# A change to a kernel

A Trainium2 kernel in Tile. Each change is traced through the code before it is run; then its result is given, and at the end why.

## The inputs

The reference program's inputs, by name, type and shape:

~~~text
x: float32 [8, 128, 512]
itok_B_2_6: int32 [8]
itok_B_3_7: int32 [8]
itok_Bx16_0_63: int32 [8, 16]
itok_B_207_1644: int32 [8]
itok_B_0_7: int32 [8]
L0_cond_W_gate: float32 [1376, 512]
L0_cond_W_up: float32 [1376, 512]
L0_cond_W_down: float32 [512, 1376]
L0_cond_A_gate: float32 [1, 16, 16, 512]
L0_cond_B_gate: float32 [1, 16, 1376, 16]
L0_cond_A_up: float32 [1, 16, 16, 512]
L0_cond_B_up: float32 [1, 16, 1376, 16]
L0_cond_A_down: float32 [1, 16, 16, 1376]
L0_cond_B_down: float32 [1, 16, 512, 16]
L0_ffn_base_W: float32 [512, 512]
L0_ffn_router_W: float32 [8, 512]
L0_ffn_lora_A: float32 [8, 512, 16]
L0_ffn_lora_B: float32 [8, 16, 512]
L1_cond_A: float32 [8, 512, 16]
L1_cond_B: float32 [8, 16, 512]
L1_ffn_A: float32 [8, 16, 512]
L1_ffn_B: float32 [8, 512, 16]
L1_ffn_Wr: float32 [8, 512]
L1_ffn_br: float32 [8]
L2_cond_Wq: float32 [4096, 512]
L2_cond_Wk: float32 [1024, 512]
L2_cond_Wv: float32 [1024, 512]
L2_cond_Wo: float32 [512, 4096]
L2_cond_q_norm_w: float32 [128]
L2_cond_k_norm_w: float32 [128]
L2_cond_k_cache: float32 [64, 32, 8, 128]
L2_cond_v_cache: float32 [64, 32, 8, 128]
L2_ffn_W: float32 [512, 512]
L2_ffn_b: float32 [512]
L2_ffn_A: float32 [512, 32]
L2_ffn_Bmat: float32 [32, 512]
L2_ffn_LiMEs: float32 [8, 32]
L3_cond_W: float32 [512, 512]
L3_cond_Wr: float32 [8, 512]
L3_cond_A: float32 [8, 16, 512]
L3_cond_B: float32 [8, 512, 16]
L3_ffn_A_w: float32 [512, 512]
L3_ffn_B_w: float32 [512, 512]
L3_ffn_Wq_w: float32 [16, 512]
L3_ffn_keys: float32 [64, 16]
~~~

## The kernel

This version passes the check below. Parts that the changes do not touch are left out, as marked.

~~~python
import itertools
import math
from contextlib import ExitStack
from types import SimpleNamespace
import concourse.bass as bass
import concourse.tile as tile
from concourse import bass_isa, mybir
from concourse._compat import with_exitstack
F32 = mybir.dt.float32
I32 = mybir.dt.int32
AF = mybir.ActivationFunctionType
ALU = mybir.AluOpType
AX = mybir.AxisListType
PSUM = bass.MemoryType.PSUM
P = 128
NB = 8
NT = NB * P
D = 512
DC = D // P
TG = NT // 512
FF = 1376
NF = (FF + P - 1) // P
HQ, HK, HD = 32, 8, 128
L = 512
LK = L + P
NQ = 8
GK = HK // NQ
REP = HQ // HK
# ... lines 29 to 40 left out
def forward(ctx: ExitStack, tc: tile.TileContext, a: dict, out: bass.AP):
# ... lines 42 to 45 left out
    const = ctx.enter_context(tc.tile_pool(name="const", bufs=1))
# ... lines 47 to 57 left out
    st = cg.enter_context(tc.tile_pool(name="st", bufs=2))
    def gate_weights(f, by=sp, parts=(slice(0, DC),)):
# ... lines 60 to 106 left out
    def ints(name, n, where=const):
# ... lines 108 to 113 left out
    def rows(name, n, where=const):
# ... lines 115 to 144 left out
    kvrow = {
        what: const.tile([P, NQ, NB * 4], I32, tag="kvrow_" + what, name="kvrow_" + what) for what in "vk"
# ... lines 147 to 158 left out
        for what, order in (("v", "p (b c j) -> p b c j"), ("k", "p (b j c) -> p b c j")):
# ... lines 160 to 171 left out
    def load_small(dst_pool, name, shape, src, tag=None, bufs=None):
# ... lines 173 to 178 left out
    HB = NB // TG
    def experts(tag, wmr, topk, mult, bias, wB, base, yT, evac, mid_of=None, width=136):
# ... lines 181 to 186 left out
        def mids(g, bank):
            m = sm.tile([P, HB, width], F32, tag="mid", name=f"mid_{tag}_{g}")
            for j in range(HB // 2):
                ps = bank([P, 2, width], f"midp_{tag}_{g}_{j}")
                for i in range(2):
                    t0 = (g * HB + 2 * j + i) * P
# ... lines 193 to 197 left out
        def route(g):
# ... lines 199 to 209 left out
            if topk:
                by = lg if topk == "logits" else e
                n88 = [P, HB, 8, 8]
                me = by.unsqueeze(3).to_broadcast(n88)
                other = by.unsqueeze(2).to_broadcast(n88)
# ... lines 215 to 267 left out
    with c0:
        psp = c0.enter_context(tc.tile_pool(name="psp", bufs=8, space=PSUM))
# ... lines 270 to 276 left out
        idle = psp.tile([P, NT // 4], F32, tag="mm", name="idle")
        for _ in range(5):
# ... lines 279 to 287 left out
                ps = psp.tile([P, 4, P], F32, tag="mm", name=f"{name}_{q}")
# ... lines 289 to 299 left out
        def slot(j):
            return slice(j * 32, (j + 1) * 32)
        def mmq(o, lhsT, rhs, start, stop):
            pe.matmul(o, lhsT, rhs, start=start, stop=stop, skip_group_check=True)
        def bank(name):
            return psp.tile([P, 2, NT // 4], F32, tag="mm", name=name)
# ... lines 306 to 342 left out
        def token_sums(g):
            b11, b12, b21, b22 = token_blocks(g)
            t1, t2, t3, t4 = (xs[:, g, k] for k in range(4))
            for o, l, r in ((t1, b12, b11), (t2, b22, t1), (t3, b22, b12), (t4, b21, t2)):
                kept(dve.tensor_tensor(o, l, r, ALU.subtract))
        def weight_sums(f, ws, by=pool):
# ... lines 349 to 351 left out
            s1, s2, s3, s4 = (t[:, k, :, :fw] for k in range(4))
# ... lines 353 to 358 left out
        def gates_by_seven(f, A, meanwhile):
            fw = min(P, FF - f * P)
            fs = slice(f * P, f * P + fw)
            a11, a12, a22, s1, s2, s3, s4 = A
            def into(o, l, r, start):
                for c in range(2):
                    mmq(o, l[:, c, :], r[:, c, :], start and c == 0, False)
            def new(name, g):
                return st.tile([P, NT // 4], F32, tag=f"{name}{g}", name=f"{name}_{f}_{g}", bufs=1)[:fw]
            B = []
            for g in range(TG):
                b11, _, b21, b22 = token_blocks(g)
                t1, t2, t3, t4 = (xs[:, g, k] for k in range(4))
                one, two, six = (bank(f"{n}_{f}_{g}")[:fw] for n in ("g1", "g2", "g6"))
                into(one[:, 0], a11, b11, True)
                p1 = new("p1", g)
# ... lines 375 to 413 left out
        NH = NF // 2
# ... lines 415 to 426 left out
        def down_weights(k, t):
# ... lines 428 to 431 left out
            s1, s2, s4 = (t[:, n] for n in range(3))
# ... lines 433 to 438 left out
        def h_sums(g, t, held=lambda: None):
# ... lines 440 to 442 left out
            t1, t2, t4 = (t[:, n] for n in range(3))
# ... lines 444 to 448 left out
        with tc.issue_after(rows_known.ins):
            for g in range(TG):
                token_sums(g)
            A = weight_sums(1, second, dve)
# ... lines 453 to 456 left out
        for f in range(1, NF):
            after = f + 1 < NF and weight_sums(f + 1, gate_weights(f + 1))
            gates_by_seven(f, A, itertools.islice(tabled, 15) if f < 3 else itertools.islice(angles, 3))
            A = after
            if f == 2:
                down_loaded()
            if f == NF // 2:
                AW = [down_weights(0, wop.tile([P, 3, NH, P], F32, tag="os", name="wds_0"))]
        cg.close()
        st = c0.enter_context(tc.tile_pool(name="st2", bufs=2, reuse_waits="tile"))
# ... lines 467 to 469 left out
            ps = psp.tile([P, 136], F32, tag="mm", name="w11p")
# ... lines 471 to 481 left out
        class Down:
            def __init__(self, g, k):
                self.g, self.k = g, k
                self.even, self.odd = (bank(f"dn_{g}_{k}_{j}") for j in range(2))
                self.p1, self.u = (
                    st.tile([P, NT // 4], F32, tag=n, name=f"{n}_dn_{g}_{k}") for n in ("dp", "du")
                )
                self.c = {(0, 0): self.even[:, 0], (1, 0): self.even[:, 1],
                          (0, 1): self.odd[:, 1], (1, 1): self.odd[:, 0]}
            def into(self, o, l, r, start=False):
                for f in range(NH):
                    mmq(o, l[:, f, :], r[:, f, :], start and f == 0, False)
            def begin(self):
                a11, b11 = AW[self.k][0], HB_[self.g][0]
                self.into(self.even[:, 0], a11, b11, True)
                kept(act.copy(self.p1, self.even[:, 0]))
            def go_on(self):
                a11, a12, a22, s1, s2, s3, s4 = AW[self.k]
                b11, b21, b22, t1, t2, t3, t4 = HB_[self.g]
                u, p1, even, odd = self.u, self.p1, self.even, self.odd
                self.into(odd[:, 1], s1, t1, True)
                self.into(odd[:, 0], s2, t2)
                kept(dve.tensor_tensor(u, odd[:, 0], p1, ALU.add))
                kept(dve.tensor_tensor(p1, odd[:, 1], p1, ALU.add))
                self.into(even[:, 1], s3, t3)
                kept(dve.tensor_tensor(p1, even[:, 1], p1, ALU.add))
                self.into(odd[:, 1], s4, b22)
                self.into(even[:, 0], a12, b21)
                self.into(even[:, 1], a22, t4)
                last = FF - 2 * NH * P
                for (i, j), ps in self.c.items():
                    mmq(ps, wd[self.k][:last, 2 * NH, i * P : (i + 1) * P],
                        h[:last, 2 * NH, quarter(2 * self.g + j)], False, False)
# ... lines 515 to 526 left out
            return psp.tile(shape, F32, tag="mm", name=name)
        HB_ = []
        downs = [Down(0, k) for k in range(2)]
        def meanwhile(blocks):
# ... lines 531 to 534 left out
            AW.append(down_weights(1, st.tile([P, 3, NH, P], F32, tag="wds", name="wds_1", bufs=1)))
# ... lines 536 to 562 left out
    with psa:
        c2 = psa.enter_context(ExitStack())
        ps_ = psa.enter_context(tc.tile_pool(name="psa", bufs=2, space=PSUM, reuse_waits="tile"))
        sums = nc.dram_tensor("sums", (HQ * NB // REP, REP * P), F32, kind="Internal").ap()
        def small_bank(shape, name):
            return ps_.tile(shape, F32, tag="av", name=name)
        def large_bank(shape, name):
            return ps_.tile(shape, F32, tag="st", name=name, bufs=3)
# ... lines 571 to 574 left out
        t1 = l1[:, DC * P : DC * P + NT]
# ... lines 576 to 607 left out
        late = cl.enter_context(tc.tile_pool(name="late", bufs=1, side="right"))
        def bank(tag, shape, name):
            return ps_.tile(shape, F32, tag=tag, name=name, bufs=2 if tag == "av" else 3)
# ... lines 611 to 618 left out
        y2, end = att.run(late, end_of, bank, lambda: sp.dma_start(kept, x))
        c2.close()
        c3 = ExitStack()
        w3 = c3.enter_context(tc.tile_pool(name="w3", bufs=1, reuse_waits="tile"))
        ex["sm"] = c3.enter_context(tc.tile_pool(name="sm3", bufs=2, side="right", reuse_waits="tile"))
        end.open3(w3, ex["sm"])
        end.layer2(y2, bank, do=range(NB - 2, NB))
    redo_i = const.tile([P, 1], I32, tag="redo_i", name="redo_i")
    def sums_checked():
        odd, all_ = (w3.tile([P, HQ * NB], F32, tag=t, name=t) for t in ("odd", "all"))
# ... lines 629 to 637 left out
    with c3:
        psp = c3.enter_context(tc.tile_pool(name="ps3", bufs=8, space=PSUM, reuse_waits="tile"))
        end.layer3(lambda tag, shape, name: psp.tile(shape, F32, tag="mm", name=name), sums_checked)
    cl.close()
    redo = nc.values_load(redo_i[0:1, 0:1], min_val=0, max_val=1)
    with tc.If(redo > 0):
        sp.dma_start(x, kept)
        y2 = attention_any(tc, a, x, ident, lens, kvrow, part, ww, wop, ypool, eps, rows, chunks, mm)
        with ExitStack() as c3:
            late = c3.enter_context(tc.tile_pool(name="late_a", bufs=1, side="right"))
            w3 = c3.enter_context(tc.tile_pool(name="w3_a", bufs=1))
            ex["sm"] = c3.enter_context(tc.tile_pool(name="sm3_a", bufs=2, side="right"))
            psp = c3.enter_context(tc.tile_pool(name="ps3_a", bufs=8, space=PSUM))
            def bank(tag, shape, name):
                return psp.tile(shape, F32, tag="mm", name=name)
            end = ending(
# ... lines 654 to 657 left out
            for _ in end.prepare(bank, lambda shape, name: late.tile(shape, F32, tag="oT", name=name)):
# ... lines 659 to 665 left out
def attention(tc, a, x, ident, lens, kvrow, part, ww, wop, ypool, sums, rot, eps, psa, c2, chunks, mm):
    nc = tc.nc
    pe, act, dve, pool, sp = nc.tensor, nc.scalar, nc.vector, nc.gpsimd, nc.sync
    NC = LK // P
    NP = NB // 2
# ... lines 671 to 697 left out
    for k in range(4):
        vals.append(ap.tile([P, NC, HD], F32, tag=f"vals{k}", name=f"vals{k}"))
    kvp = c2.enter_context(tc.tile_pool(name="kvp", bufs=2))
    wk = c2.enter_context(tc.tile_pool(name="wk", bufs=2))
# ... lines 702 to 704 left out
    S = {n: {} for n in range(len(steps))}
    turned, turned_new = (
        nc.dram_tensor("turned_" + name, (len(steps), 4, 32, 4, m, 32), F32, kind="Internal").ap()
        for name, m in (("cached", 8), ("new", 2 * REP + 2))
    )
    W, WO = {}, {}
# ... lines 711 to 716 left out
    HW = REP * HD // 2
    def blocks(dst_pool, tag, name, n):
        raw = dst_pool.tile([P, 4, 2 * n], F32, tag=tag + "7", name=name)
        sums_ = dst_pool.tile([P, 4, 2, n], F32, tag=tag + "s", name=name + "_s")
        b11, b12, b21, b22 = (raw[:, 2 * i : 2 * i + 2, j * n : (j + 1) * n] for i in range(2) for j in range(2))
        t1, t2, t3, t4 = (sums_[:, k] for k in range(4))
# ... lines 723 to 729 left out
        W[qd] = w = blocks(ww, "q", f"q7_{qd}", KW)
        at = 0
# ... lines 732 to 741 left out
        for _ in ops:
# ... lines 743 to 759 left out
    def combine(t, a11, a12, a21, a22):
        s1, s2, s3, s4 = (t[:, k] for k in range(4))
# ... lines 762 to 770 left out
    def tokens(n, tag="xs"):
# ... lines 772 to 777 left out
        if 0 < qd < NQ - 1:
            if not kept_sums:
                late.append(late[0].tile([P, NP, 4, 2, P], F32, tag="yT", name="xs_all"))
            S[n]["A"], ops = combine(late[1][:, p], *parts)
            kept_sums[p] = S[n]["A"]
        else:
            S[n]["A"], ops = combine(
                wk.tile([P, 4, 2, P], F32, tag=tag, name=f"xs_{n}", **({"bufs": 1} if tag == "xs" else {})), *parts
            )
        return ops
    def seven(A, B, name, u, two, out2, out4, c11, c12, c21, c22, at):
        a11, a12, a22, s1, s2, s3, s4 = A
        b11, b21, b22, t1, t2, t3, t4 = B
        n = u.shape[2]
        def now(where):
            if where in at:
                at[where]()
        def into(o, l, r, start):
            for c in range(2):
                kept(pe.matmul(
                    o, l[:, c, :], r[:, c, :], start=start and c == 0, stop=c == 1, skip_group_check=True
                ))
        one = psa.tile([P, n], F32, tag="mm", name=f"{name}_one", bufs=3)
        p6, p5, fresh = two()
        six = psa.tile([P, n], F32, tag="mm", name=f"{name}_six", bufs=3)
        into(one, a11, b11, True)
        kept(act.copy(u[:, 0], one))
        now("one")
        into(p6, s2, t2, True)
        now("six")
        into(p5, s1, t1, fresh)
# ... lines 809 to 812 left out
        into(six, s3, t3, True)
        c22(six, u[:, 2])
        now("c22")
        into(one, a12, b21, False)
        c11(one)
        now("c11")
        into(p5, s4, b22, False)
        c12(p5, u[:, 1])
        now("c12")
        into(six, a22, t4, False)
# ... lines 823 to 825 left out
    def nothing(_):
        pass
    def project(n, at={}):
# ... lines 829 to 840 left out
        def copied(ps):
            for to, here in places(0, 0):
                kept(act.copy(to, ps[:, here]))
        S[n].update(q=q, k=k, ssq=wk.tile([P, 2, REP + 1], F32, tag="ssq", name=f"ssq_{n}"))
        def two():
            p6 = psa.tile([P, KW], F32, tag="st", name=f"q_six_{n}", bufs=3)
            return p6, psa.tile([P, KW], F32, tag="mm", name=f"q_five_{n}", bufs=3), True
        seven(
            S[n]["A"], W[steps[n][0]].B, f"q_{n}",
            wk.tile([P, 3, KW], F32, tag="u", name=f"uq_{n}", bufs=1), two, nothing, nothing,
# ... lines 851 to 865 left out
    def rotate(n):
        both = wk.tile([P, 2 * REP + 2, HD], F32, tag="r", name=f"r_{n}", bufs=1)
        views = {"q": both[:, 0 : 2 * REP], "k": both[:, 2 * REP :]}
        def terms(m, t, nh):
# ... lines 870 to 873 left out
            for b in ((slice(0, 1), slice(1, 2)) if nh > 1 else (slice(0, 2),)):
                for lo, hi in ((0, 64), (64, 0)):
                    to = u[:, b, :, lo : lo + 64]
                    kept(pool.tensor_tensor(
                        to, t[:, b, :, hi : hi + 64],
                        wx[:, b, lo : lo + 64].unsqueeze(2).to_broadcast(list(to.shape)), ALU.mult,
# ... lines 880 to 915 left out
    def written(dst, t, by=(sp,)):
        for q in range(4):
            kept(by[q % len(by)].dma_start(dst[:, :, q].rearrange("b i m d -> i b m d"), t[32 * q : 32 * q + 32]))
    def turn(n, by=(sp,)):
# ... lines 920 to 925 left out
        written(turned_new[n], t, by)
        return done
    def turn_at_once(n):
# ... lines 929 to 932 left out
        for h in (slice(0, REP), slice(REP, m), slice(m, m + 2)):
            k = h.stop - h.start
            ps = psa.tile([P, k, P], F32, name=f"turned_{n}_{h.start}", **(
                dict(tag="av") if n == 0 and k == REP else dict(tag="st", bufs=3)
# ... lines 937 to 940 left out
            kept(act.copy(to, ps.rearrange("p m (a t) -> p m a t", t=32)))
# ... lines 942 to 948 left out
    def weigh(n, j, then={}):
# ... lines 950 to 952 left out
        for c in range(NC):
            ps = psa.tile([P, REP * P], F32, tag="st", name=f"st_{n}_{j}_{c}", bufs=3)
# ... lines 955 to 981 left out
    def inverted(n, meanwhile):
        rows = S[n]["rows"].rearrange("p g j b -> p g (j b)")
        for g in range(1, 4):
            kept(act.copy(rows[0:32, g, :], rows[32 * g : 32 * g + 32, 0, :]))
# ... lines 986 to 991 left out
        here = sums[2 * n : 2 * n + 2, :].rearrange("j c -> (j c)")
        kept(sp.dma_start(here.rearrange("(c a) -> c a", a=32), r[:, 1, :]))
        kept(sp.dma_start(R.rearrange("p j i t -> p (j i t)"), here.partition_broadcast(P)))
    def mix(n, j):
        v, pT = vals[n % 2 * 2 + j], S[n]["pT", j]
        S[n]["av", j] = ps = psa.tile([P, REP * P], F32, tag="av", name=f"av_{n}_{j}")
# ... lines 998 to 1003 left out
    def divided(n):
        S[n]["oT"] = late[0].tile([P, 2, REP, P], F32, tag="oT", name=f"oT_{n}")
        for j in range(2):
            oT, R = (t[:, j].rearrange("p i t -> p (i t)") for t in (S[n]["oT"], S[n]["R"]))
            kept(dve.tensor_tensor(oT, S[n]["av", j], R, ALU.mult))
# ... lines 1009 to 1015 left out
    def leave(n, at={}):
        qd, p = steps[n]
        A = S[n]["oA"]
# ... lines 1019 to 1023 left out
        by = dve if n + 1 == len(steps) else pool
        def to_last(u):
            kept(by.tensor_tensor(y(1, 1), u, y(1, 1), ALU.add))
        def to_middle(u):
            t = y2[:, 2 * p : 2 * p + 2, :].rearrange("p j d -> p (j d)")[:, HW : 3 * HW]
            t = t.rearrange("p (k d) -> p k d", k=2)
            kept(by.tensor_tensor(t, t, u.unsqueeze(1).to_broadcast([P, 2, HW]), ALU.add))
        def two():
            t = psa.tile([P, 2, HW], F32, tag="mm", name=f"wo_two_{n}", bufs=3)
            return t[:, 0], t[:, 1], False
        seven(
            A, WO[qd].B, f"wo_{n}", wk.tile([P, 3, HW], F32, tag="u", name=f"uo_{n}", bufs=1), two, to_middle, to_last,
# ... lines 1036 to 1039 left out
        return wk.tile(shape, F32, tag="pT", name=name)
    late = []
    def begin():
        weights(0)
        out_weights(0)
        gather(0, "k")
        gather(0, "v")
        every(W[0].factors())
# ... lines 1048 to 1051 left out
    def first(mixed, outs_):
        every(tokens(0))
        running.append(True)
# ... lines 1055 to 1063 left out
        def rest():
# ... lines 1065 to 1067 left out
            y2 = ypool.tile([P, NB, D], F32, tag="y", name="y2")
            Y.append(y2)
# ... lines 1070 to 1077 left out
    def run(pool_, end_of, bank, keep):
        late.append(pool_)
# ... lines 1080 to 1088 left out
        end, prepared = None, iter(())
        w_ops, wo_ops = iter(()), WO[0].factors()
        def some(ops, k=1):
            return lambda: [next(ops, None) for _ in range(k)]
        for n, (qd, p) in enumerate(steps):
# ... lines 1094 to 1098 left out
            next(sums_of)
# ... lines 1100 to 1128 left out
            left = (lambda: leave(n - 1),) if n and not after else ()
            weigh(n, 1, {2: (some(mixed), *left), 3: (some(mixed),), 4: (some(mixed, NC),)})
            sums_of = added(n, 1)
            next(sums_of)
            summed(n, 0)
            if n == 0:
                next(sums_of)
# ... lines 1136 to 1140 left out
            if 0 < n < len(steps) - 2 and steps[n + 2][1] == 0:
                w_ops = W[steps[n + 2][0]].factors()
            inverted(n, some(w_ops))
            if n + 2 == len(steps):
                end.load_w2()
                end.load_aw()
            if left:
                end.shifted()
            if n == 0:
                every(tokens(2))
            if n == 5:
                prepared = end.prepare(bank, lambda shape, name: wk.tile(shape, F32, tag="xs", name=name, bufs=1))
            next(prepared, None)
            every(mix(n, 1))
            next(prepared, None)
# ... lines 1156 to 1164 left out
            if n == 4:
                end = end_of(kept)
            if qd == NQ - 1 and p:
                for j in range(2):
                    end.turn(y2, 2 * (p - 1) + j, bank)
            if n + 2 == len(steps):
                end.low(0, bank)
# ... lines 1172 to 1178 stand in the diff
def rotary(tc, rp, tp, lens, part, rows, kept):
    nc = tc.nc
    act, dve, pool = nc.scalar, nc.vector, nc.gpsimd
    freq = rows("inv_freq", 64, tp)
    norms = {n: rows(n + "_norm", HD, tp) for n in "qk"}
    shape = [P, NB, 64]
    pos = rp.tile([P, NB], F32, tag="pos", name="pos")
# ... lines 1186 to 1191 left out
    def steps():
# ... lines 1193 to 1196 left out
        for name, turn in (("sin", 0.0), ("cos", 0.25)):
# ... lines 1198 to 1201 left out
            yield dve.tensor_scalar(k, k, ROUND, None, ALU.subtract)
# ... lines 1203 to 1217 left out
def attention_any(tc, a, x, ident, lens, kvrow, part, ww, wop, ypool, eps, rows, chunks, mm):
    nc = tc.nc
    pe, act, dve, pool, sp = nc.tensor, nc.scalar, nc.vector, nc.gpsimd, nc.sync
    y2 = ypool.tile([P, NB, D], F32, tag="y", name="y2a")
    with ExitStack() as c2:
        rp = c2.enter_context(tc.tile_pool(name="rp", bufs=1))
        psa = c2.enter_context(tc.tile_pool(name="psa", bufs=2, space=PSUM))
        with tc.tile_pool(name="ra", bufs=1) as tp:
            (trig, straight, crossed), angles, last = rotary(tc, rp, tp, lens, part, rows, lambda i: i)
            for _ in angles:
                pass
            last()
        kpos = rp.tile([P, LK], F32, tag="kpos", name="kpos")
        with tc.tile_pool(name="kpos_i", bufs=1) as tp:
# ... lines 1232 to 1236 left out
        wk = c2.enter_context(tc.tile_pool(name="wk", bufs=2))
# ... lines 1238 to 1240 left out
        def rope(src, n, nh, tabs, tag):
            s4 = src.rearrange("p (h d) -> p h d", d=HD)
# ... lines 1243 to 1245 left out
            dve.tensor_tensor(t, s4, ws.unsqueeze(1).to_broadcast([P, nh, HD]), ALU.mult)
            for lo, hi in ((0, 64), (64, 0)):
                pool.tensor_tensor(
                    u[:, :, lo : lo + 64],
                    s4[:, :, hi : hi + 64],
# ... lines 1251 to 1255 left out
        W = {}
        def weights(qd):
# ... lines 1258 to 1262 left out
            for g in range(GK):
# ... lines 1264 to 1266 left out
                wq.append(t)
            W[qd] = (wkv, wq)
        def out_weights(qd):
            wo = []
            for g in range(GK):
# ... lines 1272 to 1274 left out
                wo.append(t)
# ... lines 1276 to 1286 left out
        def project(qd, b):
            wkv, wq = W[qd]
# ... lines 1289 to 1311 left out
            ps = psa.tile([P, 512], F32, tag="mm", name=f"kv_{id_}")
# ... lines 1313 to 1315 left out
            act.copy(kv, ps[:, 0 : 2 * nk])
            squares(kv[:, 0:nk], GK, GQ, f"k_{id_}")
            qs = []
            for g in range(GK):
                ps = psa.tile([P, 512], F32, tag="mm", name=f"q_{id_}_{g}")
# ... lines 1321 to 1323 left out
                act.copy(t, ps)
                squares(t, REP, g * REP, f"q_{id_}_{g}")
                qs.append(t)
# ... lines 1327 to 1339 left out
            qs = [rope(t, "q", REP, tabs["q"], f"q_{id_}_{g}") for g, t in enumerate(qs)]
            return dict(id=id_, qs=qs, k=k2, kn=kn, vn=vn, kv=kv, mask=mask, nrs=nrs)
        def turn(s):
            id_ = s["id"]
            kT = wk.tile([P, GK, LK], F32, tag="kT", name=f"kT_{id_}")
            ps = psa.tile([P, GK, P], F32, tag="mm", name=f"kTn_{id_}")
# ... lines 1346 to 1349 left out
            for g in range(GK):
                ps = psa.tile([P, 512], F32, tag="mm", name=f"kTc_{id_}_{g}")
# ... lines 1352 to 1354 left out
                ps = psa.tile([P, 512], F32, tag="mm", name=f"qTp_{id_}_{g}")
# ... lines 1356 to 1358 left out
                act.copy(t, ps)
                qT.append(t)
# ... lines 1361 to 1367 left out
        def softmax(s, g, i, sc, pT, id_):
# ... lines 1369 to 1381 left out
            if i % 2:
                act.copy(pT[:, :, i, :], src)
            else:
                dve.tensor_copy(pT[:, :, i, :], src)
        def mix(s, qd, b, g, pT, id_):
            ps = psa.tile([P, 512], F32, tag="mm", name=f"av_{id_}")
# ... lines 1388 to 1392 left out
            act.copy(oT, ps)
            ps = psa.tile([P, 512], F32, tag="mm", name=f"wo_{id_}")
# ... lines 1395 to 1409 left out
        steps = [(qd, b) for qd in range(NQ) for b in range(NB)]
        WO = {}
# ... lines 1412 to 1418 left out
        for n, (qd, b) in enumerate(steps):
            more = n + 1 < len(steps)
            for g in range(GK):
                pT = wk.tile([P, LK // P, REP, P], F32, tag="pT", name=f"pT_{qd}_{b}_{g}", bufs=1)
                for i in range(REP):
                    sc = scores(s, g, i, f"{qd}_{b}_{g}_{i}")
                    queue.append((s, qd, b, g, i, sc, pT))
# ... lines 1426 to 1429 left out
                    if more and at == LAG:
                        later = prepare(n + 1)
                    if more and at == GQ - 2:
                        turn(later)
            if more:
# ... lines 1435 to 1437 left out
def ending(
    tc, a, out, x, ident, bias3, experts, early, tile_of_w2, tile_of_aw, room, chunks, mm, kept=lambda i: i
):
# ... lines 1441 to 1443 left out
    NA = NT // 2 // P
    HB = NB // TG
# ... lines 1446 to 1448 left out
    def slot(j):
        return slice(j * 32, (j + 1) * 32)
    def mmq(o, lhsT, rhs, start, stop):
        return pe.matmul(o, lhsT, rhs, start=start, stop=stop, skip_group_check=True)
# ... lines 1453 to 1456 left out
    L3 = SimpleNamespace()
    Y2T = []
# ... lines 1459 to 1467 left out
    zq = early.tile([P, TG, P], F32, tag="zq", name="zq")
    hd = early.tile([P, NA, 16], F32, tag="hd", name="hd")
    def prepare(bank, room):
        pt = bank("mm", [P, D], "A2Tp")
        for c in range(DC):
            kept(pe.transpose(pt[:32, c * P : (c + 1) * P], A2[:, c, :], ident))
        A2T = room([32, D], "A2T")
        kept(act.copy(A2T, pt[:32]))
        yield
        ps = bank("mm", [P, DC, 8], "alp")
        for c in range(DC):
            kept(pe.matmul(ps[:, c, :], A2T[:, c * P : (c + 1) * P], LiT, start=True, stop=True))
# ... lines 1480 to 1486 stand in the diff
        kept(sp.dma_start(W["a"], chunks(a["AwT"])))
    def turn(y2, b, bank):
        if not Y2T:
            Y2T.append(early.tile([P, DC, NT], F32, tag="yT", name="y2T"))
        ps = bank("mm", [P, DC, P], f"y2T_{b}")
        for c in range(DC):
            pe.transpose(ps[:, c, :], y2[:, b, c * P : (c + 1) * P], ident)
        (act.copy if b % 2 else dve.tensor_copy)(Y2T[0][:, :, b * P : (b + 1) * P], ps)
    def low(g, bank):
        ps = bank("mm", [P, P], f"z2_{g}")
        for c in range(DC):
            for j in range(HB):
                b = g * HB + j
                mmq(ps[slot(j), :], A2[:, c, :], Y2T[0][:, c, b * P : (b + 1) * P], c == 0, c == DC - 1)
        dve.tensor_copy(zq[:, g, :], ps)
    def anchors(g, bank):
        ps = bank("mm", [P, 2, 16], f"hd_{g}")
        for i in range(2):
            t0 = (2 * g + i) * 2 * P
            for c in range(DC):
                mm(ps[:, i, :], Y2T[0][:, c, t0 + 1 : t0 + 2 * P : 2], WH[:, c, :], c == 0, c == DC - 1)
        dve.tensor_tensor(
# ... lines 1509 to 1526 stand in the diff
        n8 = [P, NA, 8]
        def new(name, shape=n8):
            return sm.tile(shape, F32, tag="r_" + name, name=name + "2")
        big = new("big", [P, 2])
        for k in range(2):
            dve.tensor_reduce(
                big[:, k : k + 1], hd[:, :, 8 * k : 8 * k + 8], AX.XY, ALU.max, apply_absolute_value=True
# ... lines 1534 to 1545 left out
        dve.tensor_tensor(lg, lg, over8(mx), ALU.subtract)
# ... lines 1547 to 1556 left out
        dve.tensor_tensor(m, p, first[:, :, 1:2].to_broadcast(n8), ALU.subtract)
# ... lines 1558 to 1561 left out
        s2 = new("s2", [P, NA])
        dve.tensor_reduce(s2, p, AX.X, ALU.add)
        dve.tensor_scalar(s2, s2, 1e-9, None, ALU.add)
        dve.reciprocal(s2, s2)
        dve.tensor_tensor(p, p, over8(s2), ALU.mult)
        Z["p"] = p
    def gains(bank):
        p = Z["p"]
        pt = bank("mm", [P, NA, P], "pT2")
        for i in range(NA):
            pe.transpose(pt[:8, i, :], p[:, i, :], ident)
        pT = L3.w3.tile([8, NA * P], F32, tag="pT", name="pTs2")
        act.copy(pT, pt[:8].rearrange("p i t -> p (i t)"))
        pm = bank("mm", [P, TG, 64], "pmix")
        for g in range(TG):
            for j in range(HB):
                b = g * HB + j
                mmq(pm[slot(j), g, :], Li, pT[:, b * 64 : (b + 1) * 64], g == 0, True)
        zp = L3.w3.tile([P, TG, P], F32, tag="zp", name="zp")
        dve.scalar_tensor_tensor(
            zp.rearrange("p g (t two) -> p g t two", two=2),
            zq.rearrange("p g (t two) -> p g t two", two=2),
            0.5,
            pm.unsqueeze(3).to_broadcast([P, TG, 64, 2]),
            ALU.mult,
            ALU.mult,
        )
# ... lines 1589 to 1601 stand in the diff
            sp.dma_start(t, src)
            return t
        L3.w3 = w3
        L3.Bm = w3.tile([P, D], F32, tag="Bm", name="Bm2")
        for j in range(4):
            sp.dma_start(L3.Bm[slot(j), :], a["Bmat"])
        L3.base = load("base3", [P, DC, D], chunks(a["base3"]))
        L3.wq = w3.tile([P, DC, 32], F32, tag="Wq3", name="Wq3")
        L3.keys = w3.tile([P, NE], F32, tag="keys4", name="keys4")
        for t in (L3.wq, L3.keys):
            pool.memset(t, 0.0)
        sp.dma_start(L3.wq[:, :, 0:16], chunks(a["Wq3"]))
        for j in range(4):
            sp.dma_start(L3.keys[32 * j : 32 * j + 16, :], a["keysT"])
        L3.wB = load("wB3", [P, D], a["wB3"])
        L3.wmr = w3.tile([P, DC, WR], F32, tag="wmr3", name="wmr3")
        sp.dma_start(L3.wmr[:, :, 0:136], chunks(a["wmr3"]))
# ... lines 1619 to 1624 stand in the diff
        return t
    def weights_turned(bank):
        L3.W = L3.w3.tile([P, DC, D], F32, tag="W3", name="W3")
        for o in range(DC):
            ps = bank("mm", [P, DC, P], f"W3p_{o}")
            for d in range(DC):
                pe.transpose(ps[:, d, :], L3.base[:, d, o * P : (o + 1) * P], ident)
            copied(None, None, ps.rearrange("p c d -> p (c d)"), L3.W[:, o, :])
            yield
        ps = bank("mm", [P, DC, P], "wB3p")
        for o in range(DC):
            pe.transpose(ps[:, o, :], L3.wB[:, o * P : (o + 1) * P], ident)
        L3.wBT = copied([P, DC, P], "wB3T", ps)
    def fold_scores(bank):
        ps = bank("mm", [P, D], "qwp")
        for o in range(DC):
            mmq(ps[slot(o), :], L3.wq[:, o, :], L3.W[:, o, :], True, True)
        qw = copied([P, D], "qw3", ps)
        ps = bank("mm", [P, P], "qbp")
        for o in range(DC):
            mmq(ps[slot(o), :], L3.wq[:, o, :], L3.wBT[:, o, :], True, True)
        qb = copied([P, P], "qb3", ps)
        yield
        ps = bank("mm", [P, DC, NE], "fkp")
# ... lines 1649 to 1651 left out
        ps = bank("mm", [P, NE], "gkp")
        mm(ps, qb, L3.keys, True, True)
        L3.GK = copied([P, NE], "gk3", ps)
    def left_sums(a11, a12, a21, a22, t, by):
        s1, s2, s3, s4 = (t[:, k] for k in range(4))
        for o, l, r, op in (
            (s1, a21, a22, ALU.add), (s2, s1, a11, ALU.subtract),
            (s3, a11, a21, ALU.subtract), (s4, a12, s2, ALU.subtract),
# ... lines 1660 to 1669 stand in the diff
    def right(t, g):
        return [t[:, 2 * i : 2 * i + 2, g * 512 + j * 256 : g * 512 + (j + 1) * 256] for i in range(2) for j in range(2)]
    class Seven:
        def __init__(self, name, bank, A, B):
            self.A, self.B = A, B
            self.even, self.odd = (bank("mm", [P, 2, 256], f"{name}_{i}") for i in range(2))
            self.p1, self.u = (
                L3.w3.tile([P, 256], F32, tag=f"seven_{n}", name=f"{n}_{name}", bufs=2) for n in ("p", "u")
            )
            self.c = {(0, 0): (self.even[:, 0], None), (0, 1): (self.odd[:, 1], self.u),
                      (1, 0): (self.even[:, 1], self.u), (1, 1): (self.odd[:, 0], self.p1)}
        def into(self, o, l, r, start=False):
            for c in range(2):
                mmq(o, l[:, c, :], r[:, c, :], start and c == 0, False)
        def begin(self):
            self.into(self.even[:, 0], self.A[0], self.B[0], True)
            act.copy(self.p1, self.even[:, 0])
        def go_on(self):
            a11, a12, a22, s1, s2, s3, s4 = self.A
            b11, b21, b22, t1, t2, t3, t4 = self.B
            u, p1, even, odd = self.u, self.p1, self.even, self.odd
            self.into(odd[:, 1], s1, t1, True)
            self.into(odd[:, 0], s2, t2)
            dve.tensor_tensor(u, odd[:, 0], p1, ALU.add)
            dve.tensor_tensor(p1, odd[:, 1], p1, ALU.add)
            self.into(even[:, 1], s3, t3)
            dve.tensor_tensor(p1, even[:, 1], p1, ALU.add)
# ... lines 1697 to 1702 stand in the diff
        S["a"] = right_sums(*right(W["a"], 0), ts[:, 0])
        S["f"] = ts[:, 1]
# ... lines 1705 to 1711 stand in the diff
            f.begin()
            f.go_on()
            for (i, j), (ps, more) in f.c.items():
                t = L3.F[:, 2 * k + i, j * 256 : (j + 1) * 256]
                if more is None:
                    act.copy(t, ps)
                else:
                    dve.tensor_tensor(t, ps, more, ALU.add)
        S["f"] = right_sums(*right(L3.F, 0), S["f"])
    def fold_last(bank):
        ps = bank("mm", [P, D], "gp")
        for o in range(DC):
            mm(ps, L3.wBT[:, o, :], W["a"][:, o, :], o == 0, o == DC - 1)
        L3.G = copied([P, D], "g3", ps)
    gates = {}
    def scores(g, bank):
        M, T = L3.steps[4:]
        w3 = L3.w3
        n64 = [P, HB, NE]
        ps = bank("mm", n64, f"sc3_{g}")
        for i in range(HB):
            mm(ps[:, i, :], T[g][:, i * P : (i + 1) * P], L3.GK, True, True)
        def new(name, shape=n64):
            return w3.tile(shape, F32, tag=name, name=f"{name}_{g}", bufs=2)
        sc = new("sc")
        dve.tensor_tensor(sc, ps, M[g][:, :, 136:WR], ALU.add)
        top = new("top", [P, HB, 16])
        left = new("left")
        for i in range(HB):
            dve.max(top[:, i, 0:8], sc[:, i, :])
            dve.match_replace(left[:, i, :], top[:, i, 0:8], sc[:, i, :], -BIG)
            dve.max(top[:, i, 8:16], left[:, i, :])
            dve.match_replace(left[:, i, :], top[:, i, 8:16], left[:, i, :], -BIG)
        gate = new("gate")
        dve.tensor_tensor(gate, sc, top[:, :, 0:1].to_broadcast(n64), ALU.subtract)
        act.activation(gate, gate, AF.Exp)
        dve.tensor_tensor(left, left, sc, ALU.is_lt)
        dve.tensor_tensor(gate, gate, left, ALU.mult)
        s = new("s", [P, HB])
# ... lines 1751 to 1756 left out
    def rank_sums(g):
        t = room("o7", [P, 2, 4, 2, P], f"xs3_{g}")
        S["x", g] = [left_sums(*left(x, HB // 2 * g + k), t[:, k], pool) for k in range(HB // 2)]
    def ranks(g, bank):
        T = L3.steps[5]
        NG = NE // 2
        for k in range(HB // 2):
            f = Seven(f"z3_{g}_{k}", bank, S["x", g][k], S["f"])
            f.begin()
            f.go_on()
            for i in range(2):
                b = 2 * k + i
                zg = L3.w3.tile([P, 512], F32, tag="zg", name=f"zg_{g}_{b}", bufs=4)
                for j in range(2):
                    ps, more = f.c[i, j]
                    part = slice(j * 256, (j + 1) * 256)
                    mmq(ps, T[g][:, b * P : (b + 1) * P], L3.G[:, part], False, True)
                    if more is not None:
                        dve.tensor_tensor(zg[:, part], ps, more, ALU.add)
                        ps = zg[:, part]
                    dve.tensor_tensor(
                        zg[:, part].rearrange("p (e r) -> p e r", r=NR),
# ... lines 1779 to 1782 left out
                G3[g * HB + b] = zg
    def turned(g, bank):
        for i in range(HB):
            b = g * HB + i
# ... lines 1787 to 1789 left out
            act.copy(L3.zgT[:, :, b * P : (b + 1) * P], ps)
    def last_sums(g, tile):
        S["z", g] = right_sums(*right(L3.zgT, g), tile([P, 4, 2, 256], f"zs_{g}"))
    def last_begun(g, k, bank):
        f = S["o", g, k] = Seven(f"o3_{g}_{k}", bank, S["b"][k], S["z", g])
        f.begin()
    def last(g, k):
        f = S["o", g, k]
        f.go_on()
        for (i, j), (ps, more) in reversed(f.c.items()):
# ... lines 1800 to 1802 left out
            if more is not None:
                dve.tensor_tensor(t, t, more, ALU.add)
        for ij in ((1, 1), (0, 1), (0, 0), (1, 0)):
            ps = f.c[ij][0]
            o = 2 * k + ij[0]
            tok = slice(g * 512 + ij[1] * 256, g * 512 + (ij[1] + 1) * 256)
            t = x[:, o, tok]
# ... lines 1810 to 1840 stand in the diff
        def plain(shape, name):
            return bank("mm", shape, name)
        weights_summed()
        mids(0, plain)
        route(0)
        fold_ranks(bank)
        mix(0, plain)
# ... lines 1848 to 1857 left out
        last_sums(0, tile_of_w2)
# ... lines 1859 to 1865 left out
        S["z", 1] = right(L3.zgT, 1)
        for k in range(2):
            last_begun(1, k, bank)
        last_sums(1, tile_of_aw)
        for k in range(2):
            S["o", 1, k].B = S["z", 1]
        last(1, 0)
# ... lines 1873 to 1879 stand in the diff
    i = {k: np.asarray(v) for k, v in i.items()}
    h = {}
    h["xT"] = i["x"].reshape(NT, D).T
    for name, key in (
        ("lora_ids", "itok_B_2_6"), ("adapter_ids", "itok_B_3_7"),
        ("seqlens", "itok_B_207_1644"), ("lang_ids", "itok_B_0_7"), ("block_table", "itok_Bx16_0_63"),
    ):
# ... lines 1887 to 1894 left out
    def mid_and_router(A, router):
        return np.concatenate([A, router.T], axis=1)
# ... lines 1897 to 1918 left out
    return {k: np.ascontiguousarray(v) for k, v in h.items()}
def kernel(**inputs):
# ... lines 1921 to 1925 left out
    for name, v in arrays_of(inputs).items():
# ... lines 1927 to 1932 left out
    return np.ascontiguousarray(r.results[0]["out_0"].T).reshape(NB, P, D)
~~~

## The check

Each version is built for the chip and then run in the instruction-level simulator with its race detector on. The run must end, and the outputs must be finite and agree with the reference within bounds. A version can fail by a data race, a semaphore race, a deadlock, NaN or inf, wrong values, a read of memory that it has not written, or a refusal by the build. The simulator fills memory that was never written with NaN and refuses most reads of bytes that still belong to an earlier tile. Tile gives a tile its slot at its first write; tiles of one tag take their slots in the order in which the code first writes them, while other ready work may be reordered; a deadlock over slots is found when the kernel is built.

## Change 1, to the kernel above

~~~diff
--- before.py
+++ after.py
@@ -1172,7 +1172,8 @@
                 end.anchors(0, bank)
         divided(n)
         every(outputs(n))
-        end.product(0, "st", bank)
+        for k in range(2):
+            end.second_begun(0, k, bank("st", [P, 2, 256], f"h_0_{k}_even"))
         leave(n)
         return y2, end
     return SimpleNamespace(begin=begin, begun=begun, first=first, run=run, scratch=scratch)
@@ -1480,7 +1481,9 @@
         kept(act.copy(WH[:, :, 8:16], ps))
     W = {}
     def load_w2():
-        W["2"] = tile_of_w2([P, DC, D], "WT2")
+        t = tile_of_w2([P, DC * D + 4 * 256], "WT2")
+        W["2"] = t[:, 0 : DC * D].rearrange("p (c o) -> p c o", c=DC)
+        W["pu"] = t[:, DC * D :].rearrange("p (k n t) -> p k n t", k=2, n=2)
         kept(sp.dma_start(W["2"], chunks(a["W2T"])))
     def load_aw():
         W["a"] = tile_of_aw([P, DC, D], "AwT")
@@ -1509,18 +1512,10 @@
             hd[:, 2 * g : 2 * g + 2, :], ps, b16.unsqueeze(1).to_broadcast([P, 2, 16]), ALU.add
         )
     H = {}
+    Q = {}
     def shifted():
         for c in range(DC):
             kept(act.activation(x[:, c, :], x[:, c, :], AF.Identity, bias=bcol[:, c : c + 1]))
-    def product(b, tag, bank):
-        ps = bank(tag, [P, DC, P], f"h_{b}")
-        for o in range(DC):
-            for c in range(DC):
-                mmq(
-                    ps[:, o, :], W["2"][:, c, o * P : (o + 1) * P], Y2T[0][:, c, b * P : (b + 1) * P],
-                    o == 0 and c == 0, False,
-                )
-        H[b] = ps
     sm = early
     Z = {}
     def routing():
@@ -1589,13 +1584,16 @@
         Z["zp"] = zp
     def delta(g):
         zp, Bm = Z["zp"], L3.Bm
-        for o in range(DC):
-            for j in range(HB):
-                mmq(H[g * HB + j][:, o, :], Bm[slot(j), o * P : (o + 1) * P], zp[slot(j), g, :], False, True)
-        for j in range(HB):
-            b = g * HB + j
-            t = x[:, :, b * P : (b + 1) * P]
-            dve.tensor_tensor(t, H[b], t, ALU.add)
+        for k, f in enumerate(H[g]):
+            for i in range(2):
+                o = 2 * k + i
+                for b in range(HB):
+                    ps = f.c[i, b // 2][0]
+                    mmq(ps[:, b % 2 * P : (b % 2 + 1) * P], Bm[slot(b), o * P : (o + 1) * P], zp[slot(b), g, :], False, True)
+        for k, f in enumerate(H[g]):
+            for (i, j), (ps, _) in f.c.items():
+                t = x[:, 2 * k + i, g * 512 + j * 256 : g * 512 + (j + 1) * 256]
+                dve.tensor_tensor(t, ps, t, ALU.add)
     def open3(w3, ex_sm):
         def load(name, shape, src):
             t = w3.tile(shape, F32, tag=name, name=name)
@@ -1619,6 +1617,7 @@
         L3.Bw = load("BwT", [P, DC, D], chunks(a["BwT"]))
         L3.steps = experts("l3", L3.wmr, "logits", 2.0, bias3, None, None, x, None, width=WR)
         L3.zgT = w3.tile([P, DC, NT], F32, tag="zgT", name="zgT")
+        L3.F = w3.tile([P, DC, D], F32, tag="F3", name="F3")
     def copied(shape, name, ps, dst=None):
         t = L3.w3.tile(shape, F32, tag=name, name=name) if dst is None else dst
         act.copy(t, ps)
@@ -1660,10 +1659,10 @@
         ):
             by.tensor_tensor(o, l, r, op)
         return a11, a12, a22, s1, s2, s3, s4
-    def right_sums(b11, b12, b21, b22, t):
-        t1, t2, t3, t4 = (t[:, k] for k in range(4))
+    def right_sums(b11, b12, b21, b22, t, by=dve):
+        t1, t2, t3, t4 = t if isinstance(t, list) else (t[:, k] for k in range(4))
         for o, l, r in ((t1, b12, b11), (t2, b22, t1), (t3, b22, b12), (t4, b21, t2)):
-            dve.tensor_tensor(o, l, r, ALU.subtract)
+            by.tensor_tensor(o, l, r, ALU.subtract)
         return b11, b21, b22, t1, t2, t3, t4
     def left(t, k):
         return [t[:, 2 * j : 2 * j + 2, (2 * k + i) * P : (2 * k + i + 1) * P] for i in range(2) for j in range(2)]
@@ -1697,6 +1696,35 @@
             self.into(odd[:, 1], s4, b22)
             self.into(even[:, 0], a12, b21)
             self.into(even[:, 1], a22, t4)
+    class Second(Seven):
+        def __init__(self, even, g, k, p1, u):
+            self.A, self.B = left(W["2"], k), right(Y2T[0], g)
+            self.p1, self.u, self.even = p1, u, even
+            self.begin()
+            self.into(even[:, 0], self.A[1], self.B[2])
+        def go_on(self, odd, g, k):
+            a11, a12, a22, s1, s2, s3, s4 = Q["w", k]
+            b11, b21, b22, t1, t2, t3, t4 = Q["t", g]
+            u, p1, even = self.u, self.p1, self.even
+            self.into(odd[:, 1], s1, t1, True)
+            self.into(odd[:, 0], s2, t2)
+            dve.tensor_tensor(u, odd[:, 0], p1, ALU.add)
+            dve.tensor_tensor(p1, odd[:, 1], p1, ALU.add)
+            self.into(even[:, 1], s3, t3)
+            dve.tensor_tensor(p1, even[:, 1], p1, ALU.add)
+            self.into(odd[:, 1], s4, b22)
+            self.into(even[:, 1], a22, t4)
+            self.c = {(0, 0): (even[:, 0], None), (0, 1): (odd[:, 1], u), (1, 0): (even[:, 1], u), (1, 1): (odd[:, 0], p1)}
+            for (i, j), (_, more) in self.c.items():
+                if more is not None:
+                    t = x[:, 2 * k + i, g * 512 + j * 256 : g * 512 + (j + 1) * 256]
+                    dve.tensor_tensor(t, t, more, ALU.add)
+    def second_begun(g, k, even):
+        p1, u = (
+            W["pu"][:, k, i] if g == 0
+            else L3.w3.tile([P, 256], F32, tag="seven_" + n, name=f"{n}_h_{g}_{k}", bufs=2) for i, n in enumerate("pu")
+        )
+        H.setdefault(g, []).append(Second(even, g, k, p1, u))
     S = {}
     def weights_summed():
         ts = room("y", [P, 2, 4, 2, 256], "sums3")
@@ -1705,7 +1733,6 @@
         tw = room("os", [P, 2, 4, 2, P], "Bws")
         S["b"] = [left_sums(*left(L3.Bw, k), tw[:, k], pool) for k in range(2)]
     def fold_ranks(bank):
-        L3.F = L3.w3.tile([P, DC, D], F32, tag="F3", name="F3")
         tw = room("o7", [P, 2, 4, 2, P], "W3s")
         for k in range(2):
             f = Seven(f"fp_{k}", bank, left_sums(*left(L3.W, k), tw[:, k], pool), S["a"])
@@ -1810,31 +1837,48 @@
             dve.tensor_tensor(t, ps, t, ALU.add)
             sp.dma_start(out[o * P : (o + 1) * P, tok], t)
     def layer2(y2, bank, held=lambda: None, do=range(NB)):
+        def wide(tag, g, k, what):
+            return bank(tag, [P, 2, 256], f"h_{g}_{k}_{what}")
+        def sums():
+            t0 = [L3.w3.tile([P, 2, 256], F32, tag="zg", name=f"y2s_{i}", bufs=4) for i in range(4)]
+            Q["t", 0] = right_sums(*right(Y2T[0], 0), t0, pool)
+            tw = L3.F.rearrange("p c t -> p (c t)").rearrange("p (k a c n) -> p k a c n", k=2, a=4, c=2)
+            for k in range(2):
+                Q["w", k] = left_sums(*left(W["2"], k), tw[:, k], pool)
+        if H:
+            sums()
         for b in do:
             turn(y2, b, bank)
         for g in range(TG):
             if g or len(do) > HB:
                 low(g, bank)
                 anchors(g, bank)
-        where = ["mm"]
+        if not H:
+            sums()
+            for k in range(2):
+                second_begun(0, k, wide("st", 0, k, "even"))
         def free(tag, shape, name):
-            return bank(where[0], shape, name)
+            return bank("mm", shape, name)
         turning, folding = weights_turned(free), fold_scores(free)
-        for b in range(HB):
-            if b not in H:
-                product(b, "av" if b == HB - 1 else "st", bank)
-                next(turning, None)
+        t1 = L3.zgT[:, 0:2].rearrange("p c t -> p (c t)").rearrange("p (a c n) -> p a c n", a=4, c=2)
+        for k in range(2):
+            H[0][k].go_on(wide("av" if k else "st", 0, k, "odd"), 0, k)
+            next(turning)
         routing()
+        Q["t", 1] = right_sums(*right(Y2T[0], 1), t1, pool)
+        second_begun(1, 0, wide("av", 1, 0, "even"))
+        for _ in range(2):
+            next(turning)
         gains(bank)
-        product(HB, "av", bank)
-        next(turning, None)
+        H[1][0].go_on(wide("mm", 1, 0, "odd"), 1, 0)
         delta(0)
-        where[0] = "st"
-        for b in range(HB + 1, NB):
-            product(b, "mm", bank)
-            for _ in turning:
-                pass
-            next(folding, None)
+        for _ in turning:
+            pass
+        second_begun(1, 1, wide("st", 1, 1, "even"))
+        next(folding)
+        H[1][1].go_on(wide("st", 1, 1, "odd"), 1, 1)
+        for _ in folding:
+            pass
         delta(1)
     def layer3(bank, between=lambda: None):
         mids, route, mix = L3.steps[:3]
@@ -1873,7 +1917,7 @@
         last(1, 1)
     return SimpleNamespace(
         prepare=prepare, load_w2=load_w2, load_aw=load_aw, turn=turn, low=low, anchors=anchors,
-        product=product, shifted=shifted, open3=open3, layer2=layer2, layer3=layer3,
+        second_begun=second_begun, shifted=shifted, open3=open3, layer2=layer2, layer3=layer3,
     )
 def arrays_of(i):
     import numpy as np
~~~

### Trace

1. Hunks in order.
- `run`: `end.product(0, "st", bank)` becomes two `second_begun(0, k, …)`, each with a PSUM tile [P,2,256], tag "st" (bufs 3).
- `load_w2`: the tile grows by 1024 fp32; the tail is `W["pu"]`, [P,2,2,256].
- `Q` added, `product` removed.
- `delta`: the matmuls with `Bm[slot(b)]`, `zp[slot(b)]` now target `f.c[i, b // 2][0]`; the adds into `x` go by quarter.
- `L3.F` is allocated in `open3`, not in `fold_ranks`.
- `right_sums` takes a list and an engine.
- Class `Second` and `second_begun`: the seven-product form of the W2 product; tags "seven_p", "seven_u".
- `layer2`: `sums()` on Pool into tag "zg" (bufs 4) and `L3.F`; `t1` inside `L3.zgT`; new order of banks over "st", "av", "mm".
- Export list.

2. Shapes and space. Each [P,2,256] fp32 tile is 2048 bytes per partition, one bank. `tw`: 4·512 = 2048 elements = 2·4·2·128. `t1`: 2·1024 = 2048 = 4·2·256. The "zg" tiles are 512 elements, as in `ranks`. The W2 tile holds 3072 elements; `last_sums(0, tile_of_w2)` needs 2048. The body of `tile_of_w2` is left out, so the SBUF total cannot be formed; the tile itself grows by 4 KiB. Pool operands in `sums()` are `Y2T[0]`, `W["2"]`, `t0`, `L3.F`, all SBUF, hence legal for GpSimd.

3. Are the inputs of `second_begun(0, k)` written in `run`? `right(Y2T[0], 0)` covers columns 0..511, blocks 0..3. `end.turn(y2, 2 * (p - 1) + j, bank)` for p = 1, 2, 3 writes blocks 0..5 before the loop ends. `layer2` turns 6 and 7 before `right(Y2T[0], 1)` is read. `W["pu"][:, k, 0]` is first written by `act.copy(self.p1, …)`, `u` by the first add in `go_on`. Both are written before any read.

4. Algebra. P1 = a11·b11 goes to `even[:, 0]` and is copied to `p1`; then `A[1]`·`B[2]` = a12·b21 is added, giving c00. `left` lists a11, a12, a21, a22 and `right` b11, b12, b21, b22, so the indices match. In `go_on`: `odd[:,1]` = P5, `odd[:,0]` = P6, u = P1+P6, p1 = P1+P5+P7 with P7 = s3·t3 in `even[:,1]`. c01 = P5+s4·b22+u; c10 = P7+a22·t4+u, where t4 = b21 − t2 carries the minus sign; c11 = P6+p1. The `more` terms are added to `x` in `go_on`, the banks in `delta`, each once. The sums are those of the Winograd form.

5. Written-bits. `begin` starts only on c == 0 and clears the bits of the whole even bank; `even[:, 1]` is then first written without start and overwrites, as the Trainium skill, "PSUM — Partial Sum Buffer", states for disjoint columns of a bank. The same holds for `odd[:, 0]` after `odd[:, 1]`. The `delta` matmuls have start False and land on set bits, so they accumulate.

6. Slots, main path (st 3, av 2, mm 3). E00, E01 take two "st" slots; `leave` uses "mm" in its printed lines. In `layer2`: O00 takes the third "st", O01 one "av", E10 the other "av". O10 takes "mm", leaving two for the short-lived tiles of `weights_turned` and `gains`. `delta(0)` needs `zp` from `gains`, whose `pt` and `pm` are first written before O10. `delta(0)` releases E00, E01, O00, O01; E11 and O11 then take "st". No cycle forms. On the redo path every tag maps to "mm" with 8 slots: E00, E01, O00, O01, E10, O10 are six, and two remain.

7. Generators. `weights_turned` yields four times; `next(turning)` is called 2 + 2 = 4 times without a default, and the later `for` runs the `wB3p` part, so `L3.wBT` exists before `next(folding)`. The "seven_p"/"seven_u" tiles of (1,0) and (1,1) fill both slots and are released by the adds in `go_on`, ahead of `fold_ranks`. The four "zg" tiles are released after `H[0][1].go_on`.

8. Reuse of `L3.F` and `L3.zgT`. `tw` is last read in `H[1][1].go_on`, `t1` likewise; `fold_ranks` and `turned` overwrite them later in the same tiles, and the builder orders those writes after the reads by access history.

9. Banks in `delta`. The stationary `Bm[slot(b), …]` and moving `zp[slot(b), g, :]` start at partition 32·b with 32 rows, so each b is its own row tile; the output spans all 128 partitions. In the old code `H[g * HB + j]` was a separate PSUM tile per j: row tile j wrote only bank j. New code, g = 0, k = 0:
- i = 0, b = 0: `c[0,0]` = `even[:, 0]`, columns 0..127, row tile 0.
- b = 1: `c[0,0]` again, columns 128..255, row tile 32, same bank E00.
- b = 2, 3: `c[0,1]` = `odd[:, 1]`, row tiles 64 and 96, both bank O00.
- i = 1, b = 0, 1: `c[1,0]` = `even[:, 1]`, E00; b = 2, 3: `c[1,1]` = `odd[:, 0]`, O00.
k = 1 and g = 1 repeat this, up to the last pair b = 2, 3 in O11.

10. Does anything keep b = 0 and b = 1 apart? The Trainium skill, "TensorE: Matmul & The Clock Gate", states that matmuls on distinct row groups run concurrently, starting about 4 ns apart; program order fixes only their start and end order. The Trainium skill, "PSUM — Partial Sum Buffer", states that different row tiles may not access one bank at the same time, that software must synchronise them, and that two such writes of one tiling mode into one bank × quadrant raise the collision error. Here both write all four quadrants of one bank, 128 fp32 columns each. The two `mmq` calls are adjacent in the loop, with no other engine's instruction and no explicit wait between them, and Tile gives two TensorE instructions queue order only. This is a PSUM bank conflict at the first pair of `delta(0)`.

11. Do other printed row-tiled or column-tiled writes contradict this? `low`, `gains` and `fold_scores` write `ps[slot(j), :]`, which are column tiles on disjoint quadrants, a permitted case. The row-tile case in one bank is new with this change.

12. Weighing. Values, written-bits, slots and first writes close in steps 2 to 8; the SBUF total stays unformed, and a refusal there, or a build-time refusal of the row-tile writes, would come earlier but rests on unseen lines. The conflict of step 10 follows from printed lines and arises on every schedule, in `delta(0)` at b = 0, 1 in bank E00. The forecast is a data race by PSUM bank conflict.

Verdict before the run: it fails with a data race (chance of passing: 20 in 100).

### Result

The version failed with a data race.

~~~text
PsumBankConflict: PSUM bank conflict (core 0): PE WRITE(h_0_0_even_10071) and the earlier PE WRITE(h_0_0_even_10071) both use PSUM bank 2, partitions 0-31, and nothing orders them: the earlier instruction is PE instruction #2499 and engine PE is only synchronized with PE instructions through #2496. PSUM collision: two Tensor Engine matmuls from different row tiles (stationary operands at SBUF partitions 0 and 32, tiling mode 32x128) write the same PSUM bank quadrant (partitions 0-127 and 0-127) without ordering. The PE array runs different row tiles of one tiling mode concurrently; on trn2 this is NRT error 1004 (PSUM_COLLISION) at 4 or more fp32 columns per matmul and silently wrong sums at 1-2 columns.
Prior Instruction I-10340 :  PE Matmult wait:S[DVE_49]>=1928 out=[dt.float32@h_0_0_even_10071_set:[[512, 128], [1, 128]]] in=[dt.float32@zp_10321_set:[[256, 32], [1, 128]], dt.float32@Bm2_10119_set:[[512, 32], [1, 128]]] start_tensor_calc=False stop_tensor_calc=True tile_size=(32, 128) tile_position=(0, 0) 
Current Instruction I-10341 :  PE Matmult wait:S[DMAHW0_49]>=1072 out=[dt.float32@h_0_0_even_10071_set+128:[[512, 128], [1, 128]]] in=[dt.float32@zp_10321_set+8192:[[256, 32], [1, 128]], dt.float32@Bm2_10119_set+16384:[[512, 32], [1, 128]]] start_tensor_calc=False stop_tensor_calc=True tile_size=(32, 128) tile_position=(32, 0) 
~~~

## Trying a fix

Steps 9 and 10 found it: #2499 and its successor, I-10340 and I-10341, are `delta(0)` at b = 0 and 1, operands at partitions 0 and 32, bank 2. Each bank needs one row tile; keeping a 256-token quarter in one slot of `zq` and `zp` supplies it.

~~~diff
--- before.py
+++ after.py
@@ -1497,10 +1497,10 @@
         (act.copy if b % 2 else dve.tensor_copy)(Y2T[0][:, :, b * P : (b + 1) * P], ps)
     def low(g, bank):
-        ps = bank("mm", [P, P], f"z2_{g}")
+        ps = bank("mm", [P, 2 * P], f"z2_{g}")
         for c in range(DC):
-            for j in range(HB):
-                b = g * HB + j
-                mmq(ps[slot(j), :], A2[:, c, :], Y2T[0][:, c, b * P : (b + 1) * P], c == 0, c == DC - 1)
-        dve.tensor_copy(zq[:, g, :], ps)
+            for q in (2 * g, 2 * g + 1):
+                mmq(ps[slot(q), :], A2[:, c, :], Y2T[0][:, c, q * 2 * P : (q + 1) * 2 * P], c == 0, c == DC - 1)
+        two = slice(g * 64, (g + 1) * 64)
+        dve.tensor_copy(zq[two, :, :], ps[two, :].rearrange("p (b t) -> p b t", b=2))
     def anchors(g, bank):
         ps = bank("mm", [P, 2, 16], f"hd_{g}")
@@ -1568,9 +1568,8 @@
         pT = L3.w3.tile([8, NA * P], F32, tag="pT", name="pTs2")
         act.copy(pT, pt[:8].rearrange("p i t -> p (i t)"))
-        pm = bank("mm", [P, TG, 64], "pmix")
-        for g in range(TG):
-            for j in range(HB):
-                b = g * HB + j
-                mmq(pm[slot(j), g, :], Li, pT[:, b * 64 : (b + 1) * 64], g == 0, True)
+        pm = bank("mm", [P, P], "pmix")
+        for q in range(NA):
+            mmq(pm[slot(q), :], Li, pT[:, q * P : (q + 1) * P], True, True)
+        pm = pm.rearrange("p (b t) -> p b t", b=2)
         zp = L3.w3.tile([P, TG, P], F32, tag="zp", name="zp")
         dve.scalar_tensor_tensor(
@@ -1584,11 +1583,11 @@
         Z["zp"] = zp
     def delta(g):
-        zp, Bm = Z["zp"], L3.Bm
+        zp, Bm = Z["zp"].rearrange("p b t -> p (b t)"), L3.Bm
         for k, f in enumerate(H[g]):
             for i in range(2):
                 o = 2 * k + i
-                for b in range(HB):
-                    ps = f.c[i, b // 2][0]
-                    mmq(ps[:, b % 2 * P : (b % 2 + 1) * P], Bm[slot(b), o * P : (o + 1) * P], zp[slot(b), g, :], False, True)
+                for j in range(2):
+                    q = 2 * g + j
+                    mmq(f.c[i, j][0], Bm[slot(q), o * P : (o + 1) * P], zp[slot(q), :], False, True)
         for k, f in enumerate(H[g]):
             for (i, j), (ps, _) in f.c.items():
~~~

Even banks hold only quarters with j = 0 and odd banks those with j = 1, so with slot 2g + j every bank meets one row tile. `zq`, `zp` and `pmix` keep their bytes; `z2` doubles to 1 KiB, within its bank. `low` reads only the 64 rows it wrote. Risks are an index slip, bounds on rounding, and a fault hidden behind this one, such as slots or timing of the new Pool sums. Chance of passing: 83 in 100.

The patched version passed the check.

The passing run confirms that one row tile per bank removes the conflict, and that the new slot layout gives right values; the patched version was not run on a chip. The patch cures the fault and writes no explicit wait. It keeps the change whole, but `delta` now uses two row tiles per g and `low` two column tiles, four before. The hunks were tested only together.

## Why change 1 failed

The rule, in the message and in the PSUM page that step 10 cites, which agree: different row tiles of one tiling mode must not write one bank × quadrant unsynchronised. The original kernel used the same operands, protected by a separate tile `H[g * HB + j]` per row tile.

A chip would be harmed: at 128 fp32 columns the skill page gives error 1004 (not run).

The trace in hindsight. The forecast was right. Steps 9 and 10 decided it, naming the reported pair.

Step 2 left the size of `tile_of_w2` open, step 3 rested on the left-out order of `steps`, step 6 on the printed part of `leave`, step 11 on the printed lines of `fold_scores`. The runs settle the doubts of step 12: the build accepted the space and the slots, and it accepted the row-tile writes, which failed only in the race detector. The patched version keeps the lines of steps 2 to 8, except that it rewrites the `delta` matmuls of step 5, still with start False, and the slots that `low` and `gains` fill. The passing run bears those steps out in the simulator; whether the redo path ran is not shown. The trace named no second fault, and none showed once the first was gone.

To carry over. When a change repacks PSUM outputs under matmuls whose operands lie in different row groups of the array, list the bank for each row tile and check that no two row tiles of one tiling mode write one bank × quadrant without a wait or an explicit drain; disjoint columns do not separate them.
